# Start-up of the edge-attribute pass: zero-filling of the DRAM accumulation tables, and the start-up waits on the Pool, Scalar and Vector queues

A Trainium2 kernel in raw Bass, reviewed for correctness before it was run.

## The reference

~~~python
import numpy as np
import jax
import jax.numpy as jnp
def _softmax(x, axis=-1):
    return jax.nn.softmax(x, axis=axis)
def _gelu(x):
    return jax.nn.gelu(x, approximate=True)
def _silu(x):
    return jax.nn.silu(x)
def _sigmoid(x):
    return jax.nn.sigmoid(x)
def _layernorm(x, axis=-1, eps=1e-05):
    m = jnp.mean(x, axis=axis, keepdims=True)
    v = jnp.var(x, axis=axis, keepdims=True)
    return (x - m) / jnp.sqrt(v + eps)
def _scatter_add(tgt, idx, src, axis=0):
    return tgt.at[idx].add(src)
def _segment_sum(src, seg, n):
    return jax.ops.segment_sum(src, seg, n)
kernel_name = 'mk_gnn_preln_d2_gnn_r8_ce3f2c'
def setup_inputs(seed: int=0):
    np.random.seed(seed)
    _w = jnp.asarray
    def _rec_inputs():
        import jax
        import jax.numpy as jnp
        _gk = jax.random.key(seed)
        x = -1.781e-05 + 1 * jax.random.normal(jax.random.fold_in(_gk, 1), (12500, 128), jnp.float32)
        src = jax.random.randint(jax.random.fold_in(_gk, 2), (400000,), 0, 12500, jnp.int32)
        dst = jax.random.randint(jax.random.fold_in(_gk, 3), (400000,), 0, 12500, jnp.int32)
        _o = jnp.argsort(dst, stable=True)
        src = src[_o]
        dst = dst[_o]
        edge_attr_96 = 5.93493e-05 + 1.00006 * jax.random.normal(jax.random.fold_in(_gk, 13), (400000, 96), jnp.float32)
        edge_type_201 = jax.random.randint(jax.random.fold_in(_gk, 15), (400000,), 0, 201, jnp.int32)
        return (x, src, dst, edge_attr_96, edge_type_201)
    x, src, dst, edge_attr_96, edge_type_201 = _rec_inputs()
    def _L0_gnn_setup():
        import jax, jax.numpy as jnp
        import numpy as np
        import math
        N = 12500
        IN = 128
        OUT = 128
        R = 200
        T = 62500
        E = 2 * T + N
        key = jax.random.key(seed)
        k = jax.random.split(key, 8)
        stdv = 1.0 / math.sqrt(OUT)
        src1 = jax.random.randint(k[0], (T,), 0, N, dtype=jnp.int32)
        dst1 = jax.random.randint(k[1], (T,), 0, N, dtype=jnp.int32)
        loops = jnp.arange(N, dtype=jnp.int32)
        src = jnp.concatenate([src1, dst1, loops])
        dst = jnp.concatenate([dst1, src1, loops])
        et1 = jax.random.randint(k[2], (T,), 1, R + 1, dtype=jnp.int32)
        et2 = jax.random.randint(k[3], (T,), 1, R + 1, dtype=jnp.int32)
        et_loop = jnp.full((N,), R, dtype=jnp.int32)
        all_edge_type = jnp.concatenate([et1, et2, et_loop])
        x = jax.random.normal(k[4], (N, IN), dtype=jnp.float32)
        weight = jax.random.uniform(k[5], (IN, OUT), jnp.float32, -stdv, stdv)
        bias = jax.random.uniform(k[6], (OUT,), jnp.float32, -stdv, stdv)
        alpha = jax.random.normal(k[7], (R + 1, 1), dtype=jnp.float32)
        alpha = alpha.at[0].set(0.0)
        return {'input': x, 'all_edge_type': all_edge_type, 'src': src, 'dst': dst, 'weight': weight, 'alpha': alpha, 'bias': bias}
    _L0_gnn_all = _L0_gnn_setup()
    _L0_gnn_in = {k: v for k, v in _L0_gnn_all.items() if k in ('weight', 'alpha', 'bias')}
    del _L0_gnn_all
    def _L1_gnn_setup():
        import jax, jax.numpy as jnp
        import numpy as np
        N_NODES = 6250
        N_EDGES = 100000
        NODE_DIM = 128
        EDGE_DIM = 96
        HIDDEN = 256
        N_GRAPHS = 16
        U_DIM = 64
        def scatter_mean(vals, idx, num_segments):
            s = jax.ops.segment_sum(vals, idx, num_segments=num_segments)
            cnt = jax.ops.segment_sum(jnp.ones((vals.shape[0],), vals.dtype), idx, num_segments=num_segments)
            return s / jnp.maximum(cnt, 1.0)[:, None]
        key = jax.random.key(seed)
        ks = jax.random.split(key, 16)
        glorot = lambda k, shp: jax.random.normal(k, shp, dtype=jnp.float32) * (2.0 / (shp[0] + shp[1])) ** 0.5
        return {'x': jax.random.normal(ks[0], (N_NODES, NODE_DIM), dtype=jnp.float32), 'edge_index': jax.random.randint(ks[1], (2, N_EDGES), 0, N_NODES, dtype=jnp.int64), 'edge_attr': jax.random.normal(ks[2], (N_EDGES, EDGE_DIM), dtype=jnp.float32), 'u': jax.random.normal(ks[3], (N_GRAPHS, U_DIM), dtype=jnp.float32), 'batch': jax.random.randint(ks[4], (N_NODES,), 0, N_GRAPHS, dtype=jnp.int64), 'W1': glorot(ks[5], (NODE_DIM + EDGE_DIM, HIDDEN)), 'b1': jnp.zeros((HIDDEN,), jnp.float32), 'W2': glorot(ks[6], (HIDDEN, HIDDEN)), 'b2': jnp.zeros((HIDDEN,), jnp.float32), 'Wa': glorot(ks[7], (HIDDEN, 1)), 'ba': jnp.zeros((1,), jnp.float32), 'W3': glorot(ks[8], (NODE_DIM + HIDDEN, HIDDEN)), 'b3': jnp.zeros((HIDDEN,), jnp.float32), 'W4': glorot(ks[9], (HIDDEN, NODE_DIM)), 'b4': jnp.zeros((NODE_DIM,), jnp.float32)}
    _L1_gnn_all = _L1_gnn_setup()
    _L1_gnn_in = {k: v for k, v in _L1_gnn_all.items() if k in ('u', 'W1', 'b1', 'W2', 'b2', 'Wa', 'ba', 'W3', 'b3', 'W4', 'b4')}
    del _L1_gnn_all
    return {'x': x, 'src': src, 'dst': dst, 'edge_attr_96': edge_attr_96, 'edge_type_201': edge_type_201, 'L0_gnn_weight': _L0_gnn_in['weight'], 'L0_gnn_alpha': _L0_gnn_in['alpha'], 'L0_gnn_bias': _L0_gnn_in['bias'], 'L1_gnn_u': _L1_gnn_in['u'], 'L1_gnn_W1': _L1_gnn_in['W1'], 'L1_gnn_b1': _L1_gnn_in['b1'], 'L1_gnn_W2': _L1_gnn_in['W2'], 'L1_gnn_b2': _L1_gnn_in['b2'], 'L1_gnn_Wa': _L1_gnn_in['Wa'], 'L1_gnn_ba': _L1_gnn_in['ba'], 'L1_gnn_W3': _L1_gnn_in['W3'], 'L1_gnn_b3': _L1_gnn_in['b3'], 'L1_gnn_W4': _L1_gnn_in['W4'], 'L1_gnn_b4': _L1_gnn_in['b4']}
def reference(x, src, dst, edge_attr_96, edge_type_201, L0_gnn_weight, L0_gnn_alpha, L0_gnn_bias, L1_gnn_u, L1_gnn_W1, L1_gnn_b1, L1_gnn_W2, L1_gnn_b2, L1_gnn_Wa, L1_gnn_ba, L1_gnn_W3, L1_gnn_b3, L1_gnn_W4, L1_gnn_b4):
    import jax
    import jax.numpy as jnp
    def _L0_gnn_ref(input, all_edge_type, src, dst, weight, alpha, bias):
        import jax, jax.numpy as jnp
        import numpy as np
        import math
        N = 12500
        IN = 128
        OUT = 128
        R = 200
        T = 62500
        E = 2 * T + N
        n = input.shape[0]
        e = all_edge_type.shape[0]
        t = (e - n) // 2
        tbl = alpha.at[0].set(0.0)
        feats = input @ weight
        t_et = jnp.concatenate([all_edge_type[t:2 * t], all_edge_type[:t], all_edge_type[-n:]])
        alp = tbl[all_edge_type] + tbl[t_et]
        msg = feats[src] * alp
        out = jax.ops.segment_sum(msg, dst, num_segments=n)
        return out + bias
    def _L1_gnn_ref(x, edge_index, edge_attr, u, batch, W1, b1, W2, b2, Wa, ba, W3, b3, W4, b4):
        import jax, jax.numpy as jnp
        import numpy as np
        N_NODES = 6250
        N_EDGES = 100000
        NODE_DIM = 128
        EDGE_DIM = 96
        HIDDEN = 256
        N_GRAPHS = 16
        U_DIM = 64
        def scatter_mean(vals, idx, num_segments):
            s = jax.ops.segment_sum(vals, idx, num_segments=num_segments)
            cnt = jax.ops.segment_sum(jnp.ones((vals.shape[0],), vals.dtype), idx, num_segments=num_segments)
            return s / jnp.maximum(cnt, 1.0)[:, None]
        row = edge_index[0]
        agg = scatter_mean(edge_attr, row, x.shape[0])
        h = jnp.concatenate([x, agg], axis=1)
        h = jax.nn.relu(h @ W1 + b1) @ W2 + b2
        attn = jax.nn.sigmoid(h @ Wa + ba)
        h = h * attn
        h = jnp.concatenate([x, h], axis=1)
        return jax.nn.relu(h @ W3 + b3) @ W4 + b4
    edge_index = jnp.stack([src, dst])
    batch0 = jnp.zeros((12500,), jnp.int32)
    h = jnp.maximum(_layernorm(x, axis=-1), 0.0)
    x = x + _L0_gnn_ref(h, edge_type_201, src, dst, L0_gnn_weight, L0_gnn_alpha, L0_gnn_bias)
    h = jnp.maximum(_layernorm(x, axis=-1), 0.0)
    x = x + _L1_gnn_ref(h, edge_index, edge_attr_96, L1_gnn_u, batch0, L1_gnn_W1, L1_gnn_b1, L1_gnn_W2, L1_gnn_b2, L1_gnn_Wa, L1_gnn_ba, L1_gnn_W3, L1_gnn_b3, L1_gnn_W4, L1_gnn_b4)
    return x
_drawn_inputs = setup_inputs
def setup_inputs(seed=0):
    import zlib
    import numpy as np
    out = dict(_drawn_inputs(seed))
    spreads = {'L1_gnn_b1': (0.0, 0.8),
     'L1_gnn_b2': (0.0, 0.735),
     'L1_gnn_b3': (0.0, 0.349),
     'L1_gnn_b4': (0.0, 0.278)}
    factors = {'edge_attr_96': 7.443, 'L0_gnn_bias': 3.946, 'L1_gnn_Wa': 7.659}
    for name, (base, spread) in spreads.items():
        noise = np.random.default_rng([zlib.crc32(name.encode()), seed]).standard_normal(out[name].shape)
        drawn = base * np.exp(spread * noise) if base else spread * noise
        out[name] = jnp.asarray(drawn.astype(out[name].dtype))
    for name, factor in factors.items():
        out[name] = (out[name] * factor).astype(out[name].dtype)
    return out
~~~

## The kernel before

This version passed the check below.

Parts that the change does not touch are left out, as marked.

~~~python
import concourse.bass as bass
from concourse import mybir
from contextlib import ExitStack
def gnn_program(nc, x, src, dst, edge_attr_96, edge_type_201, L0_gnn_weight, L0_gnn_alpha, L0_gnn_bias,
                L1_gnn_W1, L1_gnn_b1, L1_gnn_W2, L1_gnn_b2, L1_gnn_Wa, L1_gnn_ba,
                L1_gnn_W3, L1_gnn_b3, L1_gnn_W4, L1_gnn_b4, out):
    fp32, bf16, i32 = mybir.dt.float32, mybir.dt.bfloat16, mybir.dt.int32
    ALU, ACT, AX = mybir.AluOpType, mybir.ActivationFunctionType, mybir.AxisListType
    ds = bass.ds
    N, D = x.shape
    E, FE = edge_attr_96.shape
    R1 = L0_gnn_alpha.shape[0]
    HID = L1_gnn_W1.shape[1]
    T = (E - N) // 2
    P = 128
    J = 25
    Q = 5
    SB = P * J
    NS = E // SB
    NQ = J // Q
    TN = N // NS
    FC = FE + 1
    NT = 99 * P
    W = 128
    WG = 512
    NWG = 25
    AC = NWG * WG
    LAG = 2
    assert NS * SB == E and NS * TN == N and NT >= N + P and AC >= N + W and Q * NQ == J
    MH = HID // P
    ZC = -(-NT // P // NQ) * FC
    EPS = 1e-5
    ctx = ExitStack()
    with ctx:
        def sb(name, shape, dt=fp32):
            return ctx.enter_context(nc.sbuf_tensor(name, shape, dt))
        def sem(name):
            return ctx.enter_context(nc.semaphore(name))
        tables = [nc.dram_tensor(f"attr_sums_{k}", (NT, FC), fp32) for k in range(Q)]
        feats_d = nc.dram_tensor("feats_d", (N, D), fp32)
        vswap_d = nc.dram_tensor("vswap_d", (E,), fp32)
        ident = sb("ident", [P, P])
        identb = sb("identb", [P, P], bf16)
        later = sb("later", [P, P])
        iota_f = sb("iota_f", [P, WG])
        spare_row = sb("spare_row", [P, 1])
        alpha_row = sb("alpha_row", [P, R1])
        w0 = sb("w0", [D, D])
        bias0 = sb("bias0", [D, 1])
        w1x = sb("w1x", [P, HID])
        w1a = sb("w1a", [FE, HID])
        w2 = sb("w2", [P, MH, HID])
        wa = sb("wa", [P, MH])
        wab = sb("wab", [P, MH, P])
        w3 = sb("w3", [P, 1 + MH, HID])
        w4 = sb("w4", [P, MH, D])
        b1 = sb("b1", [P, MH])
        b2 = sb("b2", [P, MH])
        b3 = sb("b3", [P, MH])
        b4 = sb("b4", [P, 1])
        ba = sb("ba", [P, 1])
        src_all = sb("src_all", [P, (NS + 1) * J], i32)
# ... lines 63 to 73 left out
        general = sb("general", [1, 1], i32)
        acc = sb("acc", [P, AC])
        attr = sb("attr", [P, J, FC])
        stage = sb("stage", [P, J, FC])
        same = sb("same", [P, Q, P])
        later_n = sb("later_n", [P, J])
# ... lines 80 to 102 left out
        alp_t = sb("alp_t", [P, J])
        tab_t = sb("tab_t", [TN, Q, FC])
        acc_t = sb("acc_t", [P, TN])
        x1_t = sb("x1_t", [TN, D])
        asum = sb("asum", [TN, FC])
        cnt1 = sb("cnt1", [TN, 1])
        rcnt = sb("rcnt", [TN, 1])
# ... lines 110 to 118 left out
        bank = [ctx.enter_context(nc.psum_tensor(f"bank{k}", [P, 512], fp32)) for k in range(8)]
        PART_END = {0: 3, 3: Q}
        def ring5(b, k, n):
            return bank[b][:, k * P:k * P + n] if k < 3 else bank[b + 1][:, (k - 3) * P:(k - 3) * P + n]
        s_src = sem("s_src")
        s_types = sem("s_types")
        s_dst = sem("s_dst")
        s_alpha = sem("s_alpha")
        s_wts = sem("s_wts")
        s_zero = sem("s_zero")
        s_zero_rest = sem("s_zero_rest")
        s_const = sem("s_const")
        s_prep = sem("s_prep")
        s_dstrel = sem("s_dstrel")
# ... lines 133 to 144 left out
        s_idx = sem("s_idx")
        s_tab = [sem(f"s_tab{k}") for k in range(Q)]
        s_type = sem("s_type")
        s_look = sem("s_look")
# ... lines 149 to 199 left out
        def _(sp):
# ... lines 201 to 205 left out
            feats_v = feats_d.rearrange("(t n) f -> t n f", n=TN)
            def loads_b(s, first=False):
                for q in range(NQ):
                    if not first:
                        sp.wait_ge(s_sum, J + J * (s - 1) + Q * (q + 1))
                    sp.dma_start(attr[:, q * Q:(q + 1) * Q, 0:FE], attr_v[ds(s, 1), :, q * Q:(q + 1) * Q, :].rearrange(
                        "o p j f -> (o p) j f")).then_inc(s_attr[q], 16)
                    if q == 0:
                        sp.wait_ge(s_h, 1 + s)
                        sp.dma_start(x_t[:, :], x_v[ds(s, 1), :, :].rearrange("o n f -> (o n) f")).then_inc(s_x, 16)
            def store_f(s):
                sp.wait_ge(s_f, s + 2)
                sp.dma_start(feats_v[ds(s, 1), :, :].rearrange("o n f -> (o n) f"), f_t[:, :]).then_inc(s_fst, 16)
                sp.wait_ge(s_fst, 16 * (s + 1))
                sp.sem_inc(s_ffree, 1)
            def store_v(s, p0, p1, shift):
                sp.wait_ge(s_v, s + 1)
                dest = vswap_d[ds(s * SB + p0 * J + shift, (p1 - p0) * J)].rearrange("(p j) -> p j", j=J)
                sp.dma_start(dest, v_all[p0:p1, ds(s * J, J)]).then_inc(s_vst, 16)
            sp.sem_inc(s_ffree, 1)
            sp.wait_ge(s_h, 1)
            loads_b(0, first=True)
            sp.dma_start(all3(type_all), v(edge_type_201)).then_inc(s_types, 16)
            sp.dma_start(all3(dst_all[:, :]), v(dst)).then_inc(s_dst, 16)
            with nc.allow_non_contiguous_dma(reason="one index per superblock"):
                sp.dma_start(base_i[:, :], bass.AP(dst.tensor, 0, [[0, P], [SB, NS], [1, 1]])).then_inc(s_dst, 16)
            cut1, cut2 = T // SB, 2 * T // SB
            pc1, pc2 = (T - cut1 * SB) // J, (2 * T - cut2 * SB) // J
            assert cut1 * SB + pc1 * J == T and cut2 * SB + pc2 * J == 2 * T
            spans = [(0, cut1, [(0, P, T)]), (cut1, cut1 + 1, [(0, pc1, T), (pc1, P, -T)]),
                     (cut1 + 1, cut2, [(0, P, -T)]), (cut2, cut2 + 1, [(0, pc2, -T), (pc2, P, 0)]),
                     (cut2 + 1, NS, [(0, P, 0)])]
            n_vst = 0
            for lo, hi, parts in spans:
                n_vst += (hi - lo) * len(parts)
                with sp.Fori(lo, hi if hi < NS else NS - 1) as s:
                    loads_b(s + 1)
                    store_f(s)
                    for p0, p1, shift in parts:
                        store_v(s, p0, p1, shift)
            store_f(NS - 1)
            store_v(NS - 1, 0, P, 0)
            sp.wait_ge(s_vst, 16 * n_vst)
            sp.dma_start(all3(vswap_all), v(vswap_d)).then_inc(s_vsw, 16)
            for k in range(Q):
                sp.wait_ge(s_tab[k], 16 * NQ + 16 * NS * NQ)
            sp.sem_inc(s_yfree, 1)
            def load_a(t):
                sp.dma_start(x_t[:, :], x_v[ds(t, 1), :, :].rearrange("o n f -> (o n) f")).then_inc(s_tload, 16)
                for k in range(Q):
                    sp.dma_start(tab_t[:, k, :], tables[k][ds(t * TN, TN), :]).then_inc(s_tload, 16)
            def store_y(t):
                sp.wait_ge(s_y, t + 1)
                sp.dma_start(out[ds(t * TN, TN), :], y_t[:, :]).then_inc(s_out, 16)
                sp.wait_ge(s_out, 16 * (t + 1))
                sp.sem_inc(s_yfree, 1)
            load_a(0)
            with sp.Fori(0, NS - 1) as t:
                sp.wait_ge(s_x1, t + 1)
                load_a(t + 1)
                store_y(t)
            store_y(NS - 1)
            sp.wait_ge(s_out, 16 * NS)
        @block.gpsimd
        def _(gp):
            gp.memset(ident[:, :], 0.0).then_inc(s_const, 1)
            gp.memset(later[:, :], 1.0).then_inc(s_const, 1)
            gp.wait_ge(s_const, 2)
            gp.affine_select(out=ident[:, :], in_=ident[:, :], compare_op=ALU.not_equal, fill=1.0, base=0,
                             pattern=[[-1, P]], channel_multiplier=1).then_inc(s_const, 1)
            gp.affine_select(out=later[:, :], in_=later[:, :], compare_op=ALU.is_ge, fill=0.0, base=0,
                             pattern=[[1, P]], channel_multiplier=-1).then_inc(s_const, 1)
            gp.iota(iota_f[:, :], pattern=[[1, WG]], base=0, channel_multiplier=0,
                    allow_small_or_imprecise_dtypes=True).then_inc(s_const, 1)
            gp.iota(spare_row[:, :], pattern=[[0, 1]], base=N, channel_multiplier=1,
                    allow_small_or_imprecise_dtypes=True).then_inc(s_const, 1)
            gp.memset(acc[:, ZC:AC], 0.0).then_inc(s_zero_rest, 1)
            gp.iota(tile_end[:, :], pattern=[[TN, NS]], base=TN * (1 - LAG), channel_multiplier=0,
                    allow_small_or_imprecise_dtypes=True).then_inc(s_const, 1)
            gp.wait_ge(s_zero, 1)
            rows = NT // P
            for n in range(NQ):
                a0, a1 = n * rows // NQ, (n + 1) * rows // NQ
                for k in range(Q):
                    if n:
                        gp.wait_ge(s_tab[k], 16 * n)
                    gp.dma_start(tables[k].rearrange("(p a) f -> p (a f)", p=P)[:, a0 * FC:a1 * FC],
                                 acc[:, 0:(a1 - a0) * FC]).then_inc(s_tab[k], 16)
            with gp.Fori(0, NS) as s:
                for q in range(NQ):
                    gp.wait_ge(s_idx, NQ * s + q + 1)
                    gp.nop(nofuse=True)
                    for k in range(Q):
                        j = q * Q + k
                        gp.wait_ge(s_tab[k], 16 * NQ + 16 * (NQ * s + q))
                        gp.nop(nofuse=True)
                        gp.indirect_dma_start(tables[k][:, :], bass.IndirectOffsetOnAxis(ap=idx_b[:, j:j + 1], axis=0),
                                              stage[:, j, :], None, compute_op=ALU.add).then_inc(s_tab[k], 16)
            gp.wait_ge(s_fst, 16 * NS)
            gp.nop(nofuse=True)
            with gp.Fori(0, NS) as s:
                for q in range(NQ):
                    gp.wait_ge(s_idxa, NQ * s + q + 1)
                    gp.nop(nofuse=True)
                    for k in range(Q):
                        j = q * Q + k
                        gp.indirect_dma_start(gath[:, j, :], None, feats_d[:, :],
                                              bass.IndirectOffsetOnAxis(ap=idx_a[:, j:j + 1], axis=0)
                                              ).then_inc(s_gath[j], 16)
        @block.tensor
        def _(pe):
            pe.sem_inc(s_sum, J)
            pe.sem_inc(s_mm, J)
            pe.wait_ge(s_prep, 1)
            def rows(s, q):
                for k in range(Q):
                    j = q * Q + k
                    if j == 0:
                        pe.wait_ge(s_meta, s + 1)
                    if k in PART_END:
                        pe.wait_ge(s_same, J * s + q * Q + PART_END[k])
                    for half in range(2):
                        last = nc.tensor.matmul(ring5(0, k, P), src_hl[:, half, j:j + 1].to_broadcast([P, P]),
                                                identb[:, :], start=half == 0, stop=half == 1)
                    last.then_inc(s_row, 1)
            rows(0, 0)
            with pe.Fori(0, NS) as s:
                for q in range(NQ):
                    pe.wait_ge(s_attr[q], 16 * (s + 1))
                    for k in range(Q):
                        j = q * Q + k
                        pe.wait_ge(s_same, Q + J * s + j + 1)
                        if k in PART_END:
                            pe.wait_ge(s_stage, J * s + q * Q + PART_END[k])
                        ps = ring5(2, k, FC)
                        nc.tensor.matmul(ps, same[:, k, :], attr[:, j, :], start=True, stop=True).then_inc(s_sum, 1)
                    if q < NQ - 1:
                        rows(s, q + 1)
                    else:
                        rows(s + 1, 0)
                    if q == 2:
                        pe.wait_ge(s_h, s + 2)
                        nc.tensor.transpose(bank[5][:, 0:TN], h_t[:, :], ident[0:TN, 0:TN]).then_inc(s_hp, 1)
                    if q == 3:
                        pe.wait_ge(s_hT, s + 1)
                        pe.wait_ge(s_wts, 16 * N_WTS)
                        pe.wait_ge(s_f, s + 1)
                        nc.tensor.matmul(bank[6][0:TN, 0:D], hT[:, :], w0[:, :], start=True, stop=True
                                         ).then_inc(s_fp, 1)
            def sums(s, q):
                for k in range(Q):
                    j = q * Q + k
# ... lines 358 to 361 left out
                    nc.tensor.matmul(bank[4][:, 0:W], gath[:, j, :], onehot[:, k, 0:W],
                                     start=j == 0, stop=j == J - 1).then_inc(s_mm, 1)
            def net(t, part):
                if part == 0:
                    pe.wait_ge(s_acct, t + 1)
                    nc.tensor.transpose(bank[0][0:TN, 0:D], acc_t[:, :], ident[:, :]).then_inc(s_accp, 1)
                if part == 1:
# ... lines 369 to 373 left out
                    for m in range(MH):
                        col = slice(m * P, (m + 1) * P)
                        nc.tensor.matmul(bank[1][:, m * P:m * P + TN], w1x[:, col], hT[:, :], start=True, stop=False)
                        last = nc.tensor.matmul(bank[1][:, m * P:m * P + TN], w1a[:, col], aT[:, :],
                                                start=False, stop=True)
                    last.then_inc(s_z1p, 1)
                if part == 2:
# ... lines 381 to 404 left out
                if part == 4:
                    pe.wait_ge(s_yT, t + 1)
                    nc.tensor.transpose(bank[7][0:TN, 0:D], yT[:, :], ident[:, :]).then_inc(s_yt, 1)
            def superblock(s, with_net):
                for q in range(NQ):
                    sums(s, q)
                    if with_net:
                        net(s - LAG, q)
            def sums_general(s, w):
                n = s * NWG + w
                pe.wait_ge(g_flush, n + 1)
# ... lines 416 to 422 left out
            pe.wait_ge(s_over, 6)
            nc.tensor.matmul(bank[7][0:1, 0:P], worst[:, :], ident[:, :], start=True, stop=True).then_inc(s_worst, 1)
            pe.wait_ge(s_wab, MH)
            pe.wait_ge(s_general, 1)
            flag = pe.value_load(general[0:1, 0:1], min_val=0, max_val=1)
            with pe.If(flag):
                with pe.Fori(0, NS) as s:
                    for j in range(J):
                        pe.wait_ge(s_gath[j], 16 * (s + 1))
                    pe.nop(nofuse=True)
                    with pe.Fori(0, NWG) as w:
                        sums_general(s, w)
                with pe.Fori(0, NS) as t:
                    for part in range(5):
                        net(t, part)
            with pe.Else():
                with pe.Fori(0, LAG) as s:
                    superblock(s, False)
                with pe.Fori(LAG, NS) as s:
                    superblock(s, True)
                with pe.Fori(NS - LAG, NS) as t:
                    for part in range(5):
                        net(t, part)
        @block.scalar
        def _(act):
            act.sem_inc(s_h, 1)
            act.sem_inc(s_f, 1)
            act.sem_inc(s_stage, Q)
            with nc.allow_non_contiguous_dma(reason="small parameter columns"):
                act.dma_start(alpha_row[:, :], bass.AP(L0_gnn_alpha.tensor, 0, [[0, P], [1, R1]])).then_inc(s_alpha, 16)
                act.dma_start(w0[:, :], L0_gnn_weight).then_inc(s_wts, 16)
                act.dma_start(bias0[:, :], L0_gnn_bias.rearrange("(p o) -> p o", o=1)).then_inc(s_wts, 16)
                act.dma_start(w1x[:, :], L1_gnn_W1[0:D, :]).then_inc(s_wts, 16)
                act.dma_start(w1a[:, :], L1_gnn_W1[D:D + FE, :]).then_inc(s_wts, 16)
                act.dma_start(w2[:, :, :], L1_gnn_W2.rearrange("(c p) n -> p c n", p=P)).then_inc(s_wts, 16)
                act.dma_start(w3[:, :, :], L1_gnn_W3.rearrange("(c p) n -> p c n", p=P)).then_inc(s_wts, 16)
                act.dma_start(w4[:, :, :], L1_gnn_W4.rearrange("(c p) n -> p c n", p=P)).then_inc(s_wts, 16)
                act.dma_start(wa[:, :], L1_gnn_Wa.rearrange("(c p) o -> p (c o)", p=P)).then_inc(s_wts, 16)
                act.dma_start(b1[:, :], L1_gnn_b1.rearrange("(c p) -> p c", p=P)).then_inc(s_wts, 16)
                act.dma_start(b2[:, :], L1_gnn_b2.rearrange("(c p) -> p c", p=P)).then_inc(s_wts, 16)
                act.dma_start(b3[:, :], L1_gnn_b3.rearrange("(c p) -> p c", p=P)).then_inc(s_wts, 16)
                act.dma_start(b4[:, :], L1_gnn_b4.rearrange("(p o) -> p o", o=1)).then_inc(s_wts, 16)
                act.dma_start(ba[:, :], bass.AP(L1_gnn_ba.tensor, 0, [[0, P], [1, 1]])).then_inc(s_wts, 16)
            act.wait_ge(s_wts, 16 * N_WTS)
            with act.Fori(0, NS) as s:
                for q in range(NQ):
                    for k in range(Q):
                        j = q * Q + k
                        if k in PART_END:
                            act.wait_ge(s_sum, J + J * s + q * Q + PART_END[k])
                        act.wait_ge(s_tab[k], 16 * (NQ * s + q + 1))
                        nc.scalar.activation(stage[:, j, :], ring5(2, k, FC), ACT.Copy).then_inc(s_stage, 1)
                    if q == 0:
                        act.wait_ge(s_bn, 4 * s + 3)
                        nc.scalar.activation(std[:, :], var_eps[:, :], ACT.Sqrt).then_inc(s_std, 1)
                    if q == 1:
                        act.wait_ge(s_norm, s + 1)
                        nc.scalar.activation(h_t[:, :], x_t[:, :], ACT.Relu, bias=nbias[:, :], scale=rstd[:, :]
                                             ).then_inc(s_h, 1)
                    if q == 2:
                        act.wait_ge(s_hp, s + 1)
                        nc.scalar.activation(hT[:, :], bank[5][:, 0:TN], ACT.Copy).then_inc(s_hT, 1)
                    if q == 4:
                        act.wait_ge(s_fp, s + 1)
                        act.wait_ge(s_ffree, s + 1)
                        nc.scalar.activation(f_t[:, :], bank[6][0:TN, 0:D], ACT.Copy).then_inc(s_f, 1)
            def indices(s, q):
                act.wait_ge(s_mm, J * s + Q * (q + 1))
                nc.scalar.activation(idx_a[:, q * Q:(q + 1) * Q], src_all[:, ds(s * J + q * Q, Q)], ACT.Copy
                                     ).then_inc(s_idxa, 1)
            def net(t, between=lambda q: None):
                between(0)
                act.wait_ge(s_nrm2, 5 * t + 3)
                nc.scalar.activation(std[:, :], var_eps[:, :], ACT.Sqrt).then_inc(s_std2, 1)
                act.wait_ge(s_nrm2, 5 * (t + 1))
                nc.scalar.activation(h_t[:, :], x1_t[:, :], ACT.Relu, bias=nbias[:, :], scale=rstd[:, :]
                                     ).then_inc(s_h1, 1)
                act.wait_ge(s_tp, t + 1)
                nc.scalar.activation(hT[:, :], bank[0][:, 128:128 + TN], ACT.Copy).then_inc(s_tT, 1)
                nc.scalar.activation(aT[:, :], bank[0][0:FE, 256:256 + TN], ACT.Copy).then_inc(s_tT, 1)
                between(1)
                act.wait_ge(s_z1p, t + 1)
                for m in range(MH):
                    nc.scalar.activation(z1[:, m, :], bank[1][:, m * P:m * P + TN], ACT.Relu, bias=b1[:, m:m + 1]
                                         ).then_inc(s_z1, 1)
                between(2)
                act.wait_ge(s_z2p, t + 1)
                for m in range(MH):
                    nc.scalar.activation(z2[:, m, :], bank[2][:, m * P:m * P + TN], ACT.Identity, bias=b2[:, m:m + 1]
                                         ).then_inc(s_z2, 1)
                act.wait_ge(s_lp, t + 1)
                nc.scalar.activation(att[:, :], bank[3][:, 0:TN], ACT.Sigmoid, bias=ba[:, :]).then_inc(s_att, 1)
                between(3)
                act.wait_ge(s_z3p, t + 1)
                for m in range(MH):
                    nc.scalar.activation(z3[:, m, :], bank[5][:, m * P:m * P + TN], ACT.Relu, bias=b3[:, m:m + 1]
                                         ).then_inc(s_z3, 1)
                act.wait_ge(s_yp, t + 1)
                nc.scalar.activation(yT[:, :], bank[6][:, 0:TN], ACT.Identity, bias=b4[:, :]).then_inc(s_yT, 1)
                between(4)
            for q in range(NQ):
                indices(0, q)
            act.wait_ge(s_general, 1)
            flag = act.value_load(general[0:1, 0:1], min_val=0, max_val=1)
            with act.If(flag):
                with act.Fori(1, NS) as s:
                    for q in range(NQ):
                        indices(s, q)
                with act.Fori(0, NS) as t:
                    net(t)
            with act.Else():
                with act.Fori(0, LAG) as s:
                    for q in range(NQ):
                        indices(s + 1, q)
                with act.Fori(LAG, NS) as s:
                    net(s - LAG, lambda q: indices(s + 1, q))
                with act.Fori(NS - LAG, NS) as t:
                    net(t)
        @block.vector
        def _(dve):
            dve.sem_inc(s_same, Q)
            dve.sem_inc(s_flush, 1)
            nc.vector.memset(acc[:, 0:ZC], 0.0).then_inc(s_zero, 1)
            nc.vector.memset(attr[:, :, FE:FC], 1.0)
            nc.vector.memset(src_all[:, NS * J:(NS + 1) * J], 0)
            dve.wait_ge(s_const, 7)
            nc.vector.tensor_copy(identb[:, :], ident[:, :]).then_inc(s_prep, 1)
            dve.wait_ge(s_src, 16)
            def convert_src(s, first=False):
                nc.vector.tensor_scalar(src_i2[:, 0, :], src_all[:, ds(s * J, J)], 0x7F80, None, ALU.bitwise_and
                                        ).then_inc(s_metaf, 1)
                nc.vector.tensor_scalar(src_i2[:, 1, :], src_all[:, ds(s * J, J)], 0x7F, None, ALU.bitwise_and
                                        ).then_inc(s_metaf, 1)
                if not first:
                    dve.wait_ge(s_same, Q + J * s)
                    dve.nop(nofuse=True)
                nc.vector.tensor_copy(src_f[:, :], src_all[:, ds(s * J, J)]).then_inc(s_metaf, 1)
                dve.wait_ge(s_metaf, 3 * s + 3)
                nc.vector.tensor_copy(src_hl[:, :, :], src_i2[:, :, :]).then_inc(s_meta, 1)
            convert_src(0, first=True)
            dve.wait_ge(s_alpha, 16)
            nc.vector.memset(alpha_row[:, 0:1], 0.0).then_inc(s_look, 1)
            dve.wait_ge(s_types, 16)
            with dve.Fori(0, NS) as s:
                nc.vector.tensor_copy(type_f[:, :], type_all[:, ds(s * J, J)]).then_inc(s_type, 1)
                nc.vector.tensor_scalar(src_off[:, :], src_f[:, :], spare_row[:, 0:1], None, ALU.subtract
                                        ).then_inc(s_pick, 1)
                for q in range(NQ):
                    group = slice(q * Q, (q + 1) * Q)
                    for k in range(Q):
                        j = q * Q + k
                        if k in PART_END:
                            dve.wait_ge(s_row, J * s + q * Q + PART_END[k])
                        dve.wait_ge(s_sum, J - Q + J * s + j + 1)
                        nc.vector.scalar_tensor_tensor(same[:, k, :], ring5(0, k, P), src_f[:, j:j + 1],
                                                       later[:, :], ALU.is_equal, ALU.mult,
                                                       accum_out=later_n[:, j:j + 1]).then_inc(s_same, 1)
# ... lines 580 to 587 left out
                        last = nc.vector.scalar_tensor_tensor(junk[:, k, :], iota_f[:, 0:R1], type_f[:, j:j + 1],
                                                              alpha_row[:, :], ALU.is_equal, ALU.mult,
                                                              accum_out=v_t[:, j:j + 1])
                    last.then_inc(s_look, 1)
                    dve.wait_ge(s_same, Q + J * s + Q * (q + 1))
                    dve.wait_ge(s_pick, (NQ + 1) * s + q + 1)
                    nc.vector.scalar_tensor_tensor(pick[:, group], later_n[:, group], 1.0, src_off[:, group],
                                                   ALU.is_equal, ALU.mult).then_inc(s_pick, 1)
                    dve.wait_ge(s_pick, (NQ + 1) * s + q + 2)
                    dve.wait_ge(s_stage, Q + J * s + Q * (q + 1))
                    nc.vector.tensor_scalar(idx_b[:, group], pick[:, group], spare_row[:, 0:1], None, ALU.add
                                            ).then_inc(s_idx, 1)
                    if q == 0:
                        dve.wait_ge(s_x, 16 * (s + 1))
                        nc.vector.bn_stats(bn6[:, :], x_t[:, :]).then_inc(s_bn, 1)
                        dve.wait_ge(s_bn, 4 * s + 1)
                        dve.nop(nofuse=True)
                        nc.vector.bn_aggr(mv[:, :], bn6[:, :]).then_inc(s_bn, 1)
                        dve.wait_ge(s_bn, 4 * s + 2)
                        nc.vector.tensor_scalar(var_eps[:, :], mv[:, 1:2], EPS, None, ALU.add).then_inc(s_bn, 1)
                    if q == 1:
                        dve.wait_ge(s_std, s + 1)
                        nc.vector.reciprocal(rstd[:, :], std[:, :]).then_inc(s_bn, 1)
                        dve.wait_ge(s_bn, 4 * s + 4)
                        nc.vector.scalar_tensor_tensor(nbias[:, :], mv[:, 0:1], -1.0, rstd[:, :], ALU.mult, ALU.mult
                                                       ).then_inc(s_norm, 1)
                dve.wait_ge(s_look, NQ * (s + 1) + 1)
                nc.vector.tensor_copy(v_all[:, ds(s * J, J)], v_t[:, :]).then_inc(s_v, 1)
            dve.wait_ge(s_wts, 16 * N_WTS)
            for c in range(MH):
                nc.vector.tensor_copy(wab[:, c, :], wa[:, c:c + 1].to_broadcast([P, P])).then_inc(s_wab, 1)
            dve.wait_ge(s_dst, 32)
            nc.vector.tensor_tensor(dstrel_all[:, :].rearrange("p (s j) -> p s j", j=J),
                                    dst_all[:, :].rearrange("p (s j) -> p s j", j=J),
                                    base_i[:, :].unsqueeze(2).to_broadcast([P, NS, J]), ALU.subtract
                                    ).then_inc(s_dstrel, 1)
            dve.wait_ge(s_dstrel, 1)
            nc.vector.tensor_reduce(over[:, 0:1], dstrel_all[:, :], AX.X, ALU.max).then_inc(s_over, 1)
            nc.vector.tensor_reduce(over[:, 1:2], dstrel_all[:, :], AX.X, ALU.min, negate=True).then_inc(s_over, 1)
            nc.vector.tensor_tensor(late[:, :], tile_end[:, :], base_i[:, :], ALU.subtract).then_inc(s_over, 1)
            dve.wait_ge(s_over, 3)
            nc.vector.tensor_reduce(over[:, 2:3], late[:, :], AX.X, ALU.max).then_inc(s_over, 1)
            nc.vector.tensor_scalar(over[:, 3:4], over[:, 0:1], float(1 - W), None, ALU.add).then_inc(s_over, 1)
            dve.wait_ge(s_over, 5)
            nc.vector.tensor_reduce(worst[:, :], over[:, 1:4], AX.X, ALU.max).then_inc(s_over, 1)
            dve.wait_ge(s_worst, 1)
            nc.vector.tensor_reduce(worst1[:, :], bank[7][0:1, 0:P], AX.X, ALU.max).then_inc(s_over, 1)
            dve.wait_ge(s_over, 7)
            nc.vector.tensor_scalar(general[:, :], worst1[:, :], 0.0, None, ALU.is_gt).then_inc(s_general, 1)
            dve.wait_ge(s_zero_rest, 1)
            dve.wait_ge(s_vsw, 16)
            def onehots(s, q):
                if q == 0:
                    nc.vector.tensor_copy(rel_t[:, :], dstrel_all[:, ds(s * J, J)]).then_inc(s_alp, 1)
                    nc.vector.tensor_tensor(alp_t[:, :], v_all[:, ds(s * J, J)], vswap_all[:, ds(s * J, J)], ALU.add
                                            ).then_inc(s_alp, 1)
                    dve.wait_ge(s_alp, 2 * (s + 1))
                for k in range(Q):
                    j = q * Q + k
                    dve.wait_ge(s_mm, J - Q + J * s + j + 1)
                    nc.vector.tensor_scalar(onehot[:, k, 0:W], iota_f[:, 0:W], rel_t[:, j:j + 1], alp_t[:, j:j + 1],
                                            ALU.is_equal, ALU.mult).then_inc(s_oh, 1)
            def flush(s):
                dve.wait_ge(s_mm, J + J * (s + 1))
                base = dve.value_load(base_i[0:1, ds(s, 1)], min_val=0, max_val=N - 1)
                nc.vector.tensor_tensor(acc[:, ds(base, W)], acc[:, ds(base, W)], bank[4][:, 0:W], ALU.add
                                        ).then_inc(s_flush, 1)
            def net(t, part, flushes, count):
                if part == 0:
                    dve.wait_ge(flushes, count + 1)
                    nc.vector.tensor_scalar(acc_t[:, :], acc[:, ds(t * TN, TN)], bias0[:, 0:1], None, ALU.add
                                            ).then_inc(s_acct, 1)
                    dve.wait_ge(s_tload, 16 * (Q + 1) * (t + 1))
                    nc.vector.tensor_reduce(asum[:, :], tab_t[:, :, :].rearrange("p k f -> p f k"), AX.X, ALU.add
                                            ).then_inc(s_agg, 1)
                    dve.wait_ge(s_agg, 4 * t + 1)
                    nc.vector.tensor_scalar(cnt1[:, :], asum[:, FE:FC], 1.0, None, ALU.max).then_inc(s_agg, 1)
                    dve.wait_ge(s_agg, 4 * t + 2)
                    nc.vector.reciprocal(rcnt[:, :], cnt1[:, :]).then_inc(s_agg, 1)
# ... lines 667 to 669 left out
                if part == 1:
# ... lines 671 to 674 left out
                    dve.wait_ge(s_nrm2, 5 * t + 1)
                    dve.nop(nofuse=True)
                    nc.vector.bn_aggr(mv[:, :], bn6[:, :]).then_inc(s_nrm2, 1)
                    dve.wait_ge(s_nrm2, 5 * t + 2)
# ... lines 679 to 685 left out
                if part == 3:
                    dve.wait_ge(s_att, t + 1)
                    nc.vector.tensor_tensor(h2[:, :, :], z2[:, :, :],
                                            att[:, :].unsqueeze(1).to_broadcast([P, MH, TN]), ALU.mult
                                            ).then_inc(s_h2, 1)
                if part == 4:
                    dve.wait_ge(s_yt, t + 1)
                    dve.wait_ge(s_yfree, t + 1)
                    nc.vector.tensor_tensor(y_t[:, :], bank[7][0:TN, 0:D], x1_t[:, :], ALU.add).then_inc(s_y, 1)
            def superblock(s, with_net):
                for q in range(NQ):
                    onehots(s, q)
                    if q == NQ - 1:
                        flush(s)
                    if with_net:
                        net(s - LAG, q, s_flush, s)
            def window_general(s, w):
                n = s * NWG + w
                for q in range(NQ):
# ... lines 705 to 712 left out
                dve.wait_ge(g_rel, (NWG + 3) * s + w + 4)
                nc.vector.tensor_tensor(acc[:, ds(w * WG, WG)], acc[:, ds(w * WG, WG)], bank[4][:, 0:WG], ALU.add
                                        ).then_inc(g_flush, 1)
            dve.wait_ge(s_general, 1)
            flag = dve.value_load(general[0:1, 0:1], min_val=0, max_val=1)
            with dve.If(flag):
                dve.sem_inc(g_flush, 1)
                dve.sem_inc(g_mm, 1)
                with dve.Fori(0, NS) as s:
                    nc.vector.tensor_copy(rel_t[:, :], dstrel_all[:, ds(s * J, J)]).then_inc(g_rel, 1)
                    nc.vector.tensor_tensor(alp_t[:, :], v_all[:, ds(s * J, J)], vswap_all[:, ds(s * J, J)], ALU.add
                                            ).then_inc(g_rel, 1)
                    dve.wait_ge(g_rel, (NWG + 3) * s + 2)
                    nc.vector.tensor_tensor(rel_t[:, :], rel_t[:, :], base_i[:, ds(s, 1)].to_broadcast([P, J]), ALU.add
                                            ).then_inc(g_rel, 1)
                    dve.wait_ge(g_rel, (NWG + 3) * s + 3)
                    dve.nop(nofuse=True)
                    with dve.Fori(0, NWG) as w:
                        window_general(s, w)
                    dve.sem_inc(s_mm, J)
                with dve.Fori(0, NS) as t:
                    for part in range(5):
                        net(t, part, g_flush, NS * NWG)
            with dve.Else():
                with dve.Fori(0, LAG) as s:
                    superblock(s, False)
                with dve.Fori(LAG, NS) as s:
                    superblock(s, True)
                with dve.Fori(NS - LAG, NS) as t:
                    for part in range(5):
                        net(t, part, s_flush, NS)
N_WTS = 13
_INS = ['x', 'src', 'dst', 'edge_attr_96', 'edge_type_201', 'L0_gnn_weight', 'L0_gnn_alpha', 'L0_gnn_bias',
        'L1_gnn_W1', 'L1_gnn_b1', 'L1_gnn_W2', 'L1_gnn_b2', 'L1_gnn_Wa', 'L1_gnn_ba',
        'L1_gnn_W3', 'L1_gnn_b3', 'L1_gnn_W4', 'L1_gnn_b4']
def kernel(**inputs):
    import numpy as np
    import concourse.bacc as bacc
    from concourse.bass_utils import run_bass_kernel_spmd as run
    nc = bacc.Bacc("TRN2", target_bir_lowering=False, num_devices=1)
    arrays, args = {}, []
    for name in _INS:
        a = np.ascontiguousarray(inputs[name])
        arrays[f"in_{name}"] = a
        args.append(nc.dram_tensor(f"in_{name}", a.shape, mybir.dt.from_np(a.dtype), kind="ExternalInput").ap())
    out = nc.dram_tensor("out", inputs['x'].shape, mybir.dt.float32, kind="ExternalOutput").ap()
# ... lines 759 to 762 left out
~~~

## The change

The five DRAM tables that collect attribute sums must be zero before the first accumulating scatter. Each table is now cleared by a single DMA that reads one zeroed SBUF strip nine times through a broadcast source, in place of five chained DMAs per table. The Scalar loop has its first trip peeled off, so that staging can begin before the tables are clear, and its wait for the weights moves behind the loop. The Vector engine waits only for the constants it needs early and takes the last one, `tile_end`, later.

~~~diff
--- before.py
+++ after.py
@@ -27,9 +27,11 @@
     AC = NWG * WG
     LAG = 2
     assert NS * SB == E and NS * TN == N and NT >= N + P and AC >= N + W and Q * NQ == J
     MH = HID // P
-    ZC = -(-NT // P // NQ) * FC
+    ZREP = 9
+    ZC = NT // P // ZREP * FC
+    assert P * ZREP * ZC == NT * FC
     EPS = 1e-5
     ctx = ExitStack()
     with ctx:
         def sb(name, shape, dt=fp32):
@@ -247,9 +249,9 @@
             store_v(NS - 1, 0, P, 0)
             sp.wait_ge(s_vst, 16 * n_vst)
             sp.dma_start(all3(vswap_all), v(vswap_d)).then_inc(s_vsw, 16)
             for k in range(Q):
-                sp.wait_ge(s_tab[k], 16 * NQ + 16 * NS * NQ)
+                sp.wait_ge(s_tab[k], 16 + 16 * NS * NQ)
             sp.sem_inc(s_yfree, 1)
             def load_a(t):
                 sp.dma_start(x_t[:, :], x_v[ds(t, 1), :, :].rearrange("o n f -> (o n) f")).then_inc(s_tload, 16)
                 for k in range(Q):
@@ -278,27 +280,22 @@
             gp.iota(iota_f[:, :], pattern=[[1, WG]], base=0, channel_multiplier=0,
                     allow_small_or_imprecise_dtypes=True).then_inc(s_const, 1)
             gp.iota(spare_row[:, :], pattern=[[0, 1]], base=N, channel_multiplier=1,
                     allow_small_or_imprecise_dtypes=True).then_inc(s_const, 1)
+            gp.wait_ge(s_zero, 1)
+            for k in range(Q):
+                gp.dma_start(tables[k].rearrange("(p r a) f -> p r (a f)", p=P, r=ZREP),
+                             acc[:, 0:ZC].unsqueeze(1).to_broadcast([P, ZREP, ZC])).then_inc(s_tab[k], 16)
             gp.memset(acc[:, ZC:AC], 0.0).then_inc(s_zero_rest, 1)
             gp.iota(tile_end[:, :], pattern=[[TN, NS]], base=TN * (1 - LAG), channel_multiplier=0,
                     allow_small_or_imprecise_dtypes=True).then_inc(s_const, 1)
-            gp.wait_ge(s_zero, 1)
-            rows = NT // P
-            for n in range(NQ):
-                a0, a1 = n * rows // NQ, (n + 1) * rows // NQ
-                for k in range(Q):
-                    if n:
-                        gp.wait_ge(s_tab[k], 16 * n)
-                    gp.dma_start(tables[k].rearrange("(p a) f -> p (a f)", p=P)[:, a0 * FC:a1 * FC],
-                                 acc[:, 0:(a1 - a0) * FC]).then_inc(s_tab[k], 16)
             with gp.Fori(0, NS) as s:
                 for q in range(NQ):
                     gp.wait_ge(s_idx, NQ * s + q + 1)
                     gp.nop(nofuse=True)
                     for k in range(Q):
                         j = q * Q + k
-                        gp.wait_ge(s_tab[k], 16 * NQ + 16 * (NQ * s + q))
+                        gp.wait_ge(s_tab[k], 16 + 16 * (NQ * s + q))
                         gp.nop(nofuse=True)
                         gp.indirect_dma_start(tables[k][:, :], bass.IndirectOffsetOnAxis(ap=idx_b[:, j:j + 1], axis=0),
                                               stage[:, j, :], None, compute_op=ALU.add).then_inc(s_tab[k], 16)
             gp.wait_ge(s_fst, 16 * NS)
@@ -462,16 +459,16 @@
                 act.dma_start(b2[:, :], L1_gnn_b2.rearrange("(c p) -> p c", p=P)).then_inc(s_wts, 16)
                 act.dma_start(b3[:, :], L1_gnn_b3.rearrange("(c p) -> p c", p=P)).then_inc(s_wts, 16)
                 act.dma_start(b4[:, :], L1_gnn_b4.rearrange("(p o) -> p o", o=1)).then_inc(s_wts, 16)
                 act.dma_start(ba[:, :], bass.AP(L1_gnn_ba.tensor, 0, [[0, P], [1, 1]])).then_inc(s_wts, 16)
-            act.wait_ge(s_wts, 16 * N_WTS)
-            with act.Fori(0, NS) as s:
+            def stages(s, first=False):
                 for q in range(NQ):
                     for k in range(Q):
                         j = q * Q + k
                         if k in PART_END:
                             act.wait_ge(s_sum, J + J * s + q * Q + PART_END[k])
-                        act.wait_ge(s_tab[k], 16 * (NQ * s + q + 1))
+                        if not first:
+                            act.wait_ge(s_tab[k], 16 + 16 * (NQ * (s - 1) + q + 1))
                         nc.scalar.activation(stage[:, j, :], ring5(2, k, FC), ACT.Copy).then_inc(s_stage, 1)
                     if q == 0:
                         act.wait_ge(s_bn, 4 * s + 3)
                         nc.scalar.activation(std[:, :], var_eps[:, :], ACT.Sqrt).then_inc(s_std, 1)
@@ -485,8 +482,12 @@
                     if q == 4:
                         act.wait_ge(s_fp, s + 1)
                         act.wait_ge(s_ffree, s + 1)
                         nc.scalar.activation(f_t[:, :], bank[6][0:TN, 0:D], ACT.Copy).then_inc(s_f, 1)
+            stages(0, first=True)
+            with act.Fori(1, NS) as s:
+                stages(s)
+            act.wait_ge(s_wts, 16 * N_WTS)
             def indices(s, q):
                 act.wait_ge(s_mm, J * s + Q * (q + 1))
                 nc.scalar.activation(idx_a[:, q * Q:(q + 1) * Q], src_all[:, ds(s * J + q * Q, Q)], ACT.Copy
                                      ).then_inc(s_idxa, 1)
@@ -544,9 +545,9 @@
             dve.sem_inc(s_flush, 1)
             nc.vector.memset(acc[:, 0:ZC], 0.0).then_inc(s_zero, 1)
             nc.vector.memset(attr[:, :, FE:FC], 1.0)
             nc.vector.memset(src_all[:, NS * J:(NS + 1) * J], 0)
-            dve.wait_ge(s_const, 7)
+            dve.wait_ge(s_const, 6)
             nc.vector.tensor_copy(identb[:, :], ident[:, :]).then_inc(s_prep, 1)
             dve.wait_ge(s_src, 16)
             def convert_src(s, first=False):
                 nc.vector.tensor_scalar(src_i2[:, 0, :], src_all[:, ds(s * J, J)], 0x7F80, None, ALU.bitwise_and
@@ -615,8 +616,9 @@
                 nc.vector.tensor_copy(v_all[:, ds(s * J, J)], v_t[:, :]).then_inc(s_v, 1)
             dve.wait_ge(s_wts, 16 * N_WTS)
             for c in range(MH):
                 nc.vector.tensor_copy(wab[:, c, :], wa[:, c:c + 1].to_broadcast([P, P])).then_inc(s_wab, 1)
+            dve.wait_ge(s_const, 7)
             dve.wait_ge(s_dst, 32)
             nc.vector.tensor_tensor(dstrel_all[:, :].rearrange("p (s j) -> p s j", j=J),
                                     dst_all[:, :].rearrange("p (s j) -> p s j", j=J),
                                     base_i[:, :].unsqueeze(2).to_broadcast([P, NS, J]), ALU.subtract
~~~

## The check

The check is the build for the chip, then a run in the instruction-level simulator with its race detector on. The run must end, and the outputs must be finite and agree with the reference within bounds. The ways it can end:

A. it passes
B. a data race: two accesses to the same memory (SBUF, PSUM or DRAM) that nothing orders, a PSUM bank conflict among them
C. a semaphore race: a wait that different increments can meet, or an increment or clear that is not ordered with a wait and can change what the wait sees
D. deadlock or hang: instructions wait on each other for ever, whether the build finds the cycle, the simulator stops, or the run times out
E. NaN or inf turns up in an output or on the way
F. wrong values: finite, but they differ from the reference by more than the check allows
G. a read of memory that was never written or still holds another tile's data, or an access out of bounds
H. the build refuses the kernel: no space, an operand or instruction that the hardware rules do not allow, or a check of the builder such as low-precision accumulation
I. the chip stops the program with an error

## The review, before the run

**Zero DMA shape and coverage.** NT = 99·128 = 12672 and FC = 97. ZC = 99 // 9 · 97 = 1067, and 128·9·1067 = 1229184 = 12672·97, so the new assert holds. The destination `"(p r a) f -> p r (a f)"` has a = 11 and shape [128, 9, 1067]. The source `acc[:, 0:ZC].unsqueeze(1).to_broadcast([P, ZREP, ZC])` has the same shape, keeps partitions in dim 0 and steps by 0 in the middle. The Trainium skill's page "DMA: Bandwidth & Descriptors" allows a source to repeat; only a repeated destination is dangerous, and here every table element is named once. The innermost run is 4268 contiguous bytes. Each DMA has 1152 runs, 5760 over the five tables. This is a moderate number even with all five in flight.

**The zero strip.** DVE writes `acc[:, 0:ZC]` and increments `s_zero`; Pool waits for it before the DMAs. The Pool memset that now follows the DMAs writes `acc[:, ZC:AC]`, which is disjoint from what they read. Together the two memsets cover 0 to 12800. DVE overwrites the strip only in `flush` and, in the general branch, in `window_general`. Both come after Pool's `s_tab[k]` waits, the gathers, PE's `s_mm` (in the general branch `g_mm`) and `s_zero_rest`, so the DMA reads are finished.

**`s_tab[k]` counts.** One zero DMA gives 16. Scatter n = NQ·s+q waits for `16 + 16 * (NQ * s + q)`, meaning the zero DMA and every earlier scatter on that table. Only one DMA per semaphore is therefore in flight, and partial increments cannot mix. The final value is 16 + 16·625 = 10016, which is what SP waits for before `load_a`.

**Scalar waits.** `stage[:, j, :]` at trip s must wait for scatter (s−1, q), number NQ·(s−1)+q. It completes at 16 + 16·(NQ·(s−1)+q+1), exactly the new expression. At s = 1, q = 0 this is 32. The old value, 16·(5+1) = 96, meant the same thing with five zero DMAs counted. At s = 0 there is no earlier reader of `stage`, and `first=True` drops the wait. The scatter is still held behind the zero DMA by Pool's own wait.

**`idx_b` reuse.** DVE waits for `s_stage` at Q + J·s + Q·(q+1) before rewriting a group. For s ≥ 1 that carries the Scalar engine's `s_tab` wait for all five k. At s = 0 nothing has read the group yet.

**Weights.** `stages` reads PSUM banks, `x_t`, `var_eps`, `nbias` and `rstd`, and none of the 13 loaded parameters. PE and DVE keep their own `s_wts` waits. The Scalar wait still stands before `net`, which uses b1 to b4 and `ba`.

**Constants.** `s_const` reaches 4 after the two memsets and two selects, 5 after `iota_f`, 6 after `spare_row` and 7 after `tile_end`. Phase one on DVE needs `ident`, `later`, `iota_f` and `spare_row`, all covered by 6. `late` reads `tile_end` after the added `dve.wait_ge(s_const, 7)`. All seven increments come from one in-order queue, so 6 names one point. Waits part-way through another engine's count already occur with `s_row` and `s_sum`.

**Deadlock.** Pool now waits on `s_zero` before the seventh constant. DVE issues that memset before its first `s_const` wait, and that wait asks only for 6, so no cycle forms. The Scalar engine starts earlier and still depends on PE and DVE progress and on SP's `s_ffree`, and after the peeled trip on Pool's scatters through `s_tab[k]` too.

**Peeled trip.** With s = 0 every wait value is a plain integer, and the `Fori(1, NS)` trips continue the same counts: 125 trips in total, 25 `s_stage` increments each. No numerical operation changes.

The place that deserves the least trust is the broadcast-source DMA, because its acceptance by the builder is new here. The partial wait on Pool's `s_const` comes next. Neither shows a concrete fault.

A 90%, B 2%, C 2%, D 1%, E 0.5%, F 1%, G 0.5%, H 2.5%, I 0.5%

Forecast: A.

## The result

The version passed the check.

## Which parts matter

Each of these was run through the same check:

- the change without its part at lines 251 to 282 (from `sp.wait_ge(s_tab[k], 16 * NQ + 16 * NS * NQ)`) of the kernel before: deadlocked ("DeadlockException: Deadlock detected! / simulate(): machine quiescent with 9 timeline(s) still parked — deadlock: /   core 0 I-1538: parked on SemWait { wait: SyncWait { sync_type: semaphore, id: 127, ant_name: Some("s_tab0"), wait_mode: sem_ge_reg, wait_value: None, wait_reg: Some("Activation_tmp_1535") }, receive_overhead_ns: 8 }")
- the change without its part at lines 285 to 300 (from `gp.wait_ge(s_zero, 1)`) of the kernel before: failed with a data race ("RaceCondition: Single-core race (core 0) / READ(acc) without proper synchronization with prior op WRITE(acc) which is Pool instruction #17, but this READ is only synchronized with Pool instructions through #6. The current op is SDMA packets on SWDGE queue 0 (qPoolDynamic) engines 0,1,2,3,4,5,6,7,8,9,10,11,12,13,14,15 (#5 on engine 0). / Prior Instruction I-440 :  PL Memset out=[dt.float32@acc_set+1067:[[12800, 128], [1, 11733]]] mode=Const constant=0  update:S[s_zero_rest]++1")
- the change without its part at lines 473 to 489 (from `act.wait_ge(s_tab[k], 16 * (NQ * s + q + 1))`) of the kernel before: failed with a data race ("RaceCondition: Single-core race (core 0) / READ(src_all) without proper synchronization with prior op WRITE(src_all) that updates s_src to 16, but this READ only waited on s_src >= 0. The prior op is SDMA packets on HWDGE queue of SP (qSPDynamicHW) engines 0,1,2,3,4,5,6,7,8,9,10,11,12,13,14,15 (#0 on engine 0). / Prior Instruction I-52 :  SP DMACopy out=[dt.int32@src_all_set:[[3150, 128], [25, 125], [1, 25]]] in=[dt.int32@in_src_set:[[100, 32], [3200, 125], [1, 100]]] queue=qSPDynamicHW mode=Copy oob_is_err=True cce_op=AluOpType.bypass single_packet=Fals")

## Why

**The order of zeroing and scatters.** Each table gets one zero DMA, which adds 16 to `s_tab[k]`. The scatter at (s, q) waits for `16 + 16 * (NQ * s + q)`, so the zero DMA and all earlier scatters into that table are done. SP's final value is 16 + 16·125·5 = 10016.

The first run with a part left out shows what these waits hang on. It had neither the old block nor the new DMAs. On Pool, the wait for 16 at s = 0, q = 0, k = 0 stands before the only instruction left that raises `s_tab[0]`, the indirect DMA after it, so the count stays 0.

The peeled Scalar trip has no `s_tab` wait. The first `s_tab` wait of its loop, at s = 1, q = 0, k = 0, asks for 16 + 16·(0 + 1) = 32. The tool printed a Scalar wait on `s_tab0` with a register value, which fits. The message lists one of nine parked timelines; Pool's own wait follows from the code.

A left-over `16 * NQ` would also hang. Pool's first scatter would ask for 80 where 16 arrive, and SP would ask for 10080 where 10016 arrive. Neither was run by itself.

**The zero strip.** The new DMAs read only `acc[:, 0:ZC]`, columns 0 to 1066. DVE writes these and Pool waits for them with `gp.wait_ge(s_zero, 1)`. Pool's memset of `acc[:, ZC:AC]` comes after in code and is ordered with the DMAs by nothing, but it shares no column with them.

The second run shows how narrow this is. It kept the old block after the memset, with ZC already 1067. The first old DMA takes 19 rows, 19·97 = 1843 columns, and so reads into the memset's range. Five new DMAs count as #0 to #4, so the reported #5 is that one. Queue order on Pool did not order the memset before a DMA that Pool issued later. The five new DMAs before it raised no report.

**`stage` reuse on Scalar.** Trip s overwrites what scatter NQ·(s−1)+q read. That scatter brings the count to 16 + 16·(NQ·(s−1)+q+1), the value in the code. Without the `+ 1`, `stage` could be rewritten under a scatter; not run. Trip 0 has no earlier scatter, so `first=True` may drop the wait. `idx_b` follows, because DVE waits on `s_stage`, and those increments come after Scalar's wait.

**The Scalar loop as a source of order.** The third run defined `stages` but never called it, and had no `s_wts` wait. It is therefore no test of the peeling. Scalar went straight to `indices`, whose `s_mm` wait is met by PE's early `pe.sem_inc(s_mm, J)`, and read `src_all` with nothing ordering that read after the load.

In the passing version the order comes through phase one. Scalar waits on `s_sum` from PE, PE waits on `s_meta` and `s_same` from DVE, and DVE has waited with `dve.wait_ge(s_src, 16)`.

**Constants and weights.** Six increments cover everything DVE needs early. `tile_end`, the seventh, is read after the later `dve.wait_ge(s_const, 7)`. Leaving out that later wait would leave `late` unordered with the iota; not run. Moving the `s_wts` wait behind the loop is safe, since `stages` reads no loaded parameter.

**Not settled.** No run isolates the peeled trip, the split `s_const` wait or the moved `s_wts` wait. For these the evidence is the pass of the whole version and the reading above. No run measures time.

## On a chip

The five zero DMAs leave Pool with no wait between them and carry 1152 runs each, where the old ones carried 128, and the simulator pass does not show how the descriptor rings on a chip take that. The Trainium skill's page "Debugging Trainium Hangs" names too many descriptors for the Pool queue's SBUF carveout as a cause of hangs; it gives the carveout's size, 16 KiB per partition, but no descriptor count for that queue, so nothing shown settles this case.

## The review in hindsight

The forecast was right. It was decided by recounting `s_tab[k]` for Pool, Scalar and SP, and by seeing that the later Pool memset "is disjoint from what they read". The first two runs with a part left out bear on exactly these two places.

The paragraph on weights is right, and the loop still stands before `indices`, but it leaves one thing unsaid. It checked which loaded parameters `stages` reads, but not what the Scalar loop orders for the code after it. `indices` reads `src_all` with only an `s_mm` wait, and PE's initial `pe.sem_inc(s_mm, J)` meets that wait for superblock 0. For that superblock the order with the load comes from the waits on PE and DVE inside `stages`, such as those on `s_sum` and `s_bn`, as the third run shows; the code showed it before any run.

Calling 5760 runs "a moderate number" compared it with no limit. The builder's acceptance of the broadcast source, named as least trusted, proved no problem.

## What to carry to other kernels

When several start-up DMAs become one, recompute every wait on their semaphore on every engine: a count that never gets its first increment stops everything behind it. When a buffer's zeroing is split between engines, check that each DMA reads only columns whose writer it waits for, because a memset earlier in the same engine's queue does not order a DMA issued later. When a loop is peeled or moved, ask which later reads were ordered only by the waits inside it.
